# Final per-slot normalisation and destination indices moved from the Vector engine to GpSimd; expert owner values loaded ahead of the slot loops

A Trainium2 kernel in raw Bass, reviewed for correctness before it was run.

## The reference

~~~python
import numpy as np
import jax
import jax.numpy as jnp
def _softmax(x, axis=-1):
    return jax.nn.softmax(x, axis=axis)
def _gelu(x):
    return jax.nn.gelu(x, approximate=True)
def _silu(x):
    return jax.nn.silu(x)
def _sigmoid(x):
    return jax.nn.sigmoid(x)
def _layernorm(x, axis=-1, eps=1e-05):
    m = jnp.mean(x, axis=axis, keepdims=True)
    v = jnp.var(x, axis=axis, keepdims=True)
    return (x - m) / jnp.sqrt(v + eps)
def _scatter_add(tgt, idx, src, axis=0):
    return tgt.at[idx].add(src)
def _segment_sum(src, seg, n):
    return jax.ops.segment_sum(src, seg, n)
kernel_name = 'mk_sandwich_d1_jaxref_r8_326368'
def setup_inputs(seed: int=0):
    np.random.seed(seed)
    _w = jnp.asarray
    def _L0_attn_setup():
        import jax, jax.numpy as jnp
        import numpy as np
        NUM_HEADS = 16
        key = jax.random.key(seed)
        k1, k2, k3 = jax.random.split(key, 3)
        B, S, H = (2, 256, 256)
        x = jax.random.normal(k1, (B, S, H), dtype=jnp.float32)
        lim_qkv = (6.0 / (H + 3 * H)) ** 0.5
        lim_out = (6.0 / (H + H)) ** 0.5
        Wqkv = jax.random.uniform(k2, (3 * H, H), jnp.float32, -lim_qkv, lim_qkv)
        bqkv = jnp.zeros((3 * H,), jnp.float32)
        Wout = jax.random.uniform(k3, (H, H), jnp.float32, -lim_out, lim_out)
        bout = jnp.zeros((H,), jnp.float32)
        return {'x': x, 'Wqkv': Wqkv, 'bqkv': bqkv, 'Wout': Wout, 'bout': bout}
    _L0_attn_in = _L0_attn_setup()
    def _L0_ffn_setup():
        import jax, jax.numpy as jnp
        import numpy as np
        B, S, D, F, E, K = (2, 256, 256, 512, 8, 1)
        def _silu_mul(gu):
            g, u = jnp.split(gu, 2, axis=-1)
            return jax.nn.silu(g) * u
        def _moe_forward(hidden_states, router_w, w_gate_up, w_down, shared_gate_up, shared_down, top_k=K):
            b, s, d = hidden_states.shape
            x = hidden_states.reshape(-1, d)
            router_logits = x @ router_w.T
            topk_vals, topk_ids = jax.lax.top_k(router_logits, top_k)
            gate = jax.nn.sigmoid(topk_vals.astype(jnp.float32)).astype(x.dtype)
            xs = (x[:, None, :] * gate[:, :, None]).reshape(-1, d)
            ids_flat = topk_ids.reshape(-1)
            n_experts = w_gate_up.shape[0]
            def body(acc, inp):
                wg, wd, e = inp
                h = _silu_mul(xs @ wg)
                o = h @ wd
                mask = (ids_flat == e)[:, None]
                return (acc + jnp.where(mask, o, jnp.zeros((), o.dtype)), None)
            acc0 = jnp.zeros_like(xs)
            routed, _ = jax.lax.scan(body, acc0, (w_gate_up, w_down, jnp.arange(n_experts)))
            routed = routed.reshape(-1, top_k, d).sum(1)
            shared = _silu_mul(x @ shared_gate_up) @ shared_down
            return (routed + shared).reshape(b, s, d)
        key = jax.random.key(seed)
        ks = jax.random.split(key, 6)
        scale = 0.02
        return {'hidden_states': jax.random.normal(ks[0], (B, S, D), jnp.float32), 'router_w': jax.random.normal(ks[1], (E, D), jnp.float32) * scale, 'w_gate_up': jax.random.normal(ks[2], (E, D, 2 * F), jnp.float32) * scale, 'w_down': jax.random.normal(ks[3], (E, F, D), jnp.float32) * scale, 'shared_gate_up': jax.random.normal(ks[4], (D, 2 * F), jnp.float32) * scale, 'shared_down': jax.random.normal(ks[5], (F, D), jnp.float32) * scale}
    _L0_ffn_in = _L0_ffn_setup()
    _d = {'L0_attn_x': _L0_attn_in['x'], 'L0_attn_Wqkv': _L0_attn_in['Wqkv'], 'L0_attn_bqkv': _L0_attn_in['bqkv'], 'L0_attn_Wout': _L0_attn_in['Wout'], 'L0_attn_bout': _L0_attn_in['bout'], 'L0_ffn_router_w': _L0_ffn_in['router_w'], 'L0_ffn_w_gate_up': _L0_ffn_in['w_gate_up'], 'L0_ffn_w_down': _L0_ffn_in['w_down'], 'L0_ffn_shared_gate_up': _L0_ffn_in['shared_gate_up'], 'L0_ffn_shared_down': _L0_ffn_in['shared_down']}
    _x0 = _d['L0_attn_x']
    _d['L0_attn_x'] = jax.random.normal(jax.random.fold_in(jax.random.key(seed), 1), (2, 512, 256), dtype=_x0.dtype)
    del _x0
    return _d
def reference(L0_attn_x, L0_attn_Wqkv, L0_attn_bqkv, L0_attn_Wout, L0_attn_bout, L0_ffn_router_w, L0_ffn_w_gate_up, L0_ffn_w_down, L0_ffn_shared_gate_up, L0_ffn_shared_down):
    def _L0_attn_ref(x, Wqkv, bqkv, Wout, bout):
        import jax, jax.numpy as jnp
        import numpy as np
        NUM_HEADS = 16
        B, S, H = x.shape
        nh = NUM_HEADS
        hd = H // nh
        qkv = jnp.einsum('bsh,oh->bso', x, Wqkv) + bqkv
        q, k, v = jnp.split(qkv, 3, axis=-1)
        q = q.reshape(B, S, nh, hd).transpose(0, 2, 1, 3)
        k = k.reshape(B, S, nh, hd).transpose(0, 2, 1, 3)
        v = v.reshape(B, S, nh, hd).transpose(0, 2, 1, 3)
        scale = hd ** (-0.5)
        scores = jnp.einsum('bhqd,bhkd->bhqk', q, k) * scale
        causal = jnp.triu(jnp.ones((S, S), dtype=bool), k=1)
        scores = jnp.where(causal, -jnp.inf, scores)
        attn = jax.nn.softmax(scores, axis=-1)
        out = jnp.einsum('bhqk,bhkd->bhqd', attn, v)
        out = out.transpose(0, 2, 1, 3).reshape(B, S, H)
        return jnp.einsum('bsh,oh->bso', out, Wout) + bout
    def _L0_ffn_ref(hidden_states, router_w, w_gate_up, w_down, shared_gate_up, shared_down):
        import jax, jax.numpy as jnp
        import numpy as np
        B, S, D, F, E, K = (2, 256, 256, 512, 8, 1)
        def _silu_mul(gu):
            g, u = jnp.split(gu, 2, axis=-1)
            return jax.nn.silu(g) * u
        def _moe_forward(hidden_states, router_w, w_gate_up, w_down, shared_gate_up, shared_down, top_k=K):
            b, s, d = hidden_states.shape
            x = hidden_states.reshape(-1, d)
            router_logits = x @ router_w.T
            topk_vals, topk_ids = jax.lax.top_k(router_logits, top_k)
            gate = jax.nn.sigmoid(topk_vals.astype(jnp.float32)).astype(x.dtype)
            xs = (x[:, None, :] * gate[:, :, None]).reshape(-1, d)
            ids_flat = topk_ids.reshape(-1)
            n_experts = w_gate_up.shape[0]
            def body(acc, inp):
                wg, wd, e = inp
                h = _silu_mul(xs @ wg)
                o = h @ wd
                mask = (ids_flat == e)[:, None]
                return (acc + jnp.where(mask, o, jnp.zeros((), o.dtype)), None)
            acc0 = jnp.zeros_like(xs)
            routed, _ = jax.lax.scan(body, acc0, (w_gate_up, w_down, jnp.arange(n_experts)))
            routed = routed.reshape(-1, top_k, d).sum(1)
            shared = _silu_mul(x @ shared_gate_up) @ shared_down
            return (routed + shared).reshape(b, s, d)
        return _moe_forward(hidden_states, router_w, w_gate_up, w_down, shared_gate_up, shared_down)
    x = L0_attn_x
    x = x + _layernorm(_L0_attn_ref(_layernorm(x, axis=-1), L0_attn_Wqkv, L0_attn_bqkv, L0_attn_Wout, L0_attn_bout), axis=-1)
    x = x + _layernorm(_L0_ffn_ref(_layernorm(x, axis=-1), L0_ffn_router_w, L0_ffn_w_gate_up, L0_ffn_w_down, L0_ffn_shared_gate_up, L0_ffn_shared_down), axis=-1)
    return x
_drawn_inputs = setup_inputs
def setup_inputs(seed=0):
    import zlib
    import numpy as np
    out = dict(_drawn_inputs(seed))
    spreads = {'L0_attn_bqkv': (0.0, 0.1), 'L0_attn_bout': (0.0, 0.1)}
    factors = {}
    for name, (base, spread) in spreads.items():
        noise = np.random.default_rng([zlib.crc32(name.encode()), seed]).standard_normal(out[name].shape)
        drawn = base * np.exp(spread * noise) if base else spread * noise
        out[name] = jnp.asarray(drawn.astype(out[name].dtype))
    for name, factor in factors.items():
        out[name] = (out[name] * factor).astype(out[name].dtype)
    return out
~~~

## The kernel before

This version passed the check below.

Parts that the change does not touch are left out, as marked.

~~~python
from contextlib import ExitStack
import concourse.bass as bass
from concourse import mybir
ALU = mybir.AluOpType
ACT = mybir.ActivationFunctionType
AX = mybir.AxisListType
F32 = mybir.dt.float32
F32R = mybir.dt.float32r
BF16 = mybir.dt.bfloat16
U32 = mybir.dt.uint32
ENGINE = mybir.EngineType
P = 128
NEG = -1e30
EPS = 1e-5
class Banks:
    def __init__(self, units, n_first=0, first=()):
        self.names = [n for n, _ in units]
        self.index = {n: i for i, n in enumerate(self.names)}
        self.who = dict(units)
        self.banks = [first[i % len(first)] if i < n_first else (i - n_first) % 8 for i in range(len(units))]
    def bank(self, name):
        return self.banks[self.index[name]]
# ... lines 23 to 30 left out
def build_block(nc, x, Wqkv, bqkv, Wout, bout, router_w, w_gate_up, w_down, shared_gate_up, shared_down, out):
    NB, S, D = x.shape
    H, HD = 16, 16
    NT = NB * S // P
    TB = S // P
    KC = D // P
    E, _, F2 = w_gate_up.shape
    F = F2 // 2
    FC = F // P
    SLOTS = NT + E - 1
    NG = 4
    SCALE = float(HD) ** -0.5
    assert (D, HD, S, TB, KC, E, F) == (256, 16, 512, 4, 2, 8, 512)
    ctx = ExitStack()
    with ctx:
        def sem(name):
            return ctx.enter_context(nc.semaphore(name))
        BASE = 16544
        KB = 1024
        def at(name, shape, dt, offset):
            return nc.alloc_sbuf_tensor_at(name, shape, dt, offset=BASE + offset)
        ROW = 2 * D + 1
# ... lines 53 to 153 left out
        ps = ctx.enter_context(nc.psum_tensor("ps", [P, 8, 512], F32))
# ... lines 155 to 157 left out
        xs_dram = nc.dram_tensor("xs_dram", (SLOTS * P, ROW), F32).ap()
        ysh_dram = nc.dram_tensor("ysh_dram", (SLOTS * P, D), F32).ap()
# ... lines 160 to 244 left out
        GROUPS = NB * NG
        LAG = 3
        M_BANKS = 11
# ... lines 248 to 263 left out
        def m_before(n):
            same = [k for k in range(max(n - 6, 0), n) if m_bank(k) == m_bank(n)]
            return same[-1] if same else None
        def owner(s, engine):
            return nc.values_load(own_u[0:1, s:s + 1], engines=(engine,), min_val=0, max_val=E - 1,
                                  skip_runtime_bounds_check_because="own_u is clamped to 0..E-1 when it is written")
        def owned_half(e, half):
            return wgu_sb[:, bass.ds(e * (KC * F2), KC * F2)].rearrange("p (k n) -> p k n", k=KC)[:, :, F * half:F * half + F]
        MT_ORDER = [2 * (j % 2) + j // 2 for j in range(4)]
# ... lines 273 to 276 left out
        def _(sp):
# ... lines 278 to 283 left out
            for rows, width in ((xs_dram, ROW), (ysh_dram, D)):
                sp.dma_start(rows.rearrange("(s p) d -> p s d", p=P),
                             zero_sb[:, 0:width].unsqueeze(1).to_broadcast([P, SLOTS, width])).then_inc(slots_zeroed, 16)
            sp.wait_ge(prep_filled, len(prep_units))
            sp.wait_ge(prep_dve, prep.emptied("SK17", "D"))
# ... lines 289 to 318 left out
            def load_rows(s):
                if s >= 5:
                    sp.wait_ge(final_ready, s - 4)
                sp.dma_start(xin[:, s % 5, :], xs_dram[s * P:s * P + P, :]).then_inc(xin_loaded[s % 5], 16)
            def load_shared(s):
                if s >= 2:
# ... lines 325 to 337 left out
        def _(pool):
            steps = 0
            def step(ins):
                nonlocal steps
                steps += 1
                ins.then_inc(pool_step, 1)
            step(pool.memset(ident[:, :], 0.0))
            step(pool.memset(mhalf[:, :], -0.5))
            pool.memset(zero_sb[:, :], 0.0).then_inc(zero_ready, 1)
            pool.wait_ge(pool_step, steps)
            step(pool.affine_select(out=ident[:, :], in_=ident[:, :], compare_op=ALU.not_equal, fill=1.0,
                                    base=0, pattern=[[-1, P]], channel_multiplier=1))
            pool.wait_ge(pool_step, steps)
            pool.memset(k_ones[:, :], 0.0).then_inc(consts_ready, 1)
            norms = 0
            def rstd_of(tiles):
                nonlocal norms
                norms += 1
                pool.wait_ge(var_ready, norms)
                pool.tensor_tensor(rstd[:, tiles], var_e[:, tiles], mhalf[:, tiles], ALU.pow).then_inc(rstd_ready, 1)
            rstd_of(slice(0, TB))
            pool.iota(left_sb, [[-P, NT]], base=NT * P, channel_multiplier=-1,
                      allow_small_or_imprecise_dtypes=True).then_inc(consts_ready, 1)
# ... lines 361 to 364 left out
            step(pool.memset(v_sb[:, :, :, 16:32], 1.0))
            pool.wait_ge(pool_step, steps)
            sel_v = sel[:, :, :, :].rearrange("p m h (r x) -> p m (h r) x", r=2)
            for m, part in ((0, 0), (0, 2), (1, 1), (2, 0), (2, 1), (3, 2)):
# ... lines 369 to 379 left out
            for r in (48, 49):
                pool.wait_ge(pool_step, steps)
                step(pool.affine_select(out=k_ones[:, :], in_=k_ones[:, :], compare_op=ALU.not_equal, fill=1.0,
                                        base=-r, pattern=[[-64, 2]], channel_multiplier=1))
            pool.wait_ge(pool_step, steps)
            pool.memset(rmax[:, :, :], 0.0).then_inc(consts_ready, 1)
            rstd_of(slice(TB, 2 * TB))
            def causal(g, u):
                pool.wait_ge(exp_done, 5 * g + u + 1)
# ... lines 389 to 399 left out
            def shared_lo(n):
                for c in n:
# ... lines 402 to 405 left out
                    else:
                        o, r, h = (w[:, 2 * (c - 4):2 * (c - 4) + 2, :] for w in (sdn_lo, sdn_raw, sdn_hi))
                    pool.tensor_tensor(o, r, h.bitcast(F32), ALU.subtract).then_inc(sh_lo, 1)
            for s in range(LAG, GROUPS + LAG):
                for u in range(5):
                    causal(s - LAG, u)
                if s == GROUPS:
                    shared_lo([0, 1])
                    rstd_of(slice(0, TB))
                if s == GROUPS + 1:
                    shared_lo([2, 3])
                    rstd_of(slice(0, TB))
            shared_lo([4, 5])
            pool.wait_ge(o_filled, GROUPS)
            step(pool.memset(lt_b[:, :], 1.0))
            step(pool.memset(ones_b[:, :], 1.0))
            step(pool.memset(ones_e[:, :], 1.0))
            step(pool.iota(desc[:, :], [[-1, E]], base=E, channel_multiplier=0, allow_small_or_imprecise_dtypes=True))
            step(pool.iota(thr[:, :], [[P, E]], base=0, channel_multiplier=0, allow_small_or_imprecise_dtypes=True))
            step(pool.iota(slot_no[:, :], [[1, 16]], base=0, channel_multiplier=0, allow_small_or_imprecise_dtypes=True))
            pool.wait_ge(pool_step, steps)
            pool.affine_select(out=lt_b[:, :], in_=lt_b[:, :], compare_op=ALU.is_gt, fill=0.0, base=0,
                               pattern=[[1, P]], channel_multiplier=-1).then_inc(rconsts_ready, 1)
            rstd_of(slice(TB, 2 * TB))
            rstd_of(slice(TB, 2 * TB))
            pool.wait_ge(slots_zeroed, 32)
            pool.wait_ge(pos_ready, 1)
            for t in range(NT):
                pool.wait_ge(gated_ready, t + 1)
                pool.indirect_dma_start(xs_dram, bass.IndirectOffsetOnAxis(pos_u[:, t:t + 1], 0),
                                        row_sb[:, t, :], None).then_inc(scattered, 16)
            for t in range(NT):
                pool.wait_ge(post_act, post.emptied(f"DN{t // TB}{t % TB // 2}", "A"))
                pool.indirect_dma_start(ysh_dram, bass.IndirectOffsetOnAxis(pos_u[:, t:t + 1], 0),
                                        ysh_sb[:, t, :], None).then_inc(ysh_scattered, 16)
            out_rows = out.rearrange("b s d -> (b s) d")
            for s in range(SLOTS):
                rstd_of(slice(s % NT, s % NT + 1))
                pool.wait_ge(final_ready, s + 1)
                pool.indirect_dma_start(out_rows, bass.IndirectOffsetOnAxis(dest_u[:, s:s + 1], 0), ysl[:, s % 4, :], None,
                                        bounds_check=NT * P - 1, oob_is_err=False).then_inc(out_scattered[s % 4], 16)
            for i in range(4):
                pool.wait_ge(out_scattered[i], 16 * ((SLOTS - i + 3) // 4))
        @block.scalar
        def _(act):
            act.dma_start(wqkv_raw[:, :, :], Wqkv.rearrange("(r p) d -> p r d", p=P)).then_inc(w_loaded, 16)
            act.dma_start(wout_raw[:, :, :], Wout.rearrange("(r p) d -> p r d", p=P)).then_inc(w_loaded, 16)
            act.dma_start(rw_sb[0:E, :], router_w).then_inc(w_loaded, 16)
            act.dma_start(bqk_raw[0:4, :], bqkv[0:2 * D].rearrange("(m p) -> m p", p=P)).then_inc(w_loaded, 16)
            act.dma_start(bv_bc[:, :], row_broadcast(bqkv, 2 * D, D)).then_inc(bias_loaded, 16)
            def prep_unit(name, out_ap, in_ap, **kw):
                act.wait_ge(prep_filled, prep.filled(name))
                act.activation(out_ap, in_ap, ACT.Identity if kw else ACT.Copy, **kw).then_inc(prep_act, 1)
            wT_f = wT_hi[:, :, :].rearrange("p k n -> p (k n)")
            for i in range(3):
                prep_unit(f"W{i}", wT_f[:, 512 * i:512 * i + 512], ps[:, prep.bank(f"W{i}"), :])
            prep_unit("WO", woT_hi[:, :, :].rearrange("p k n -> p (k n)"), ps[:, prep.bank("WO"), :])
            act.wait_ge(prep_filled, prep.filled("RW"))
            act.activation(bqk[:, :], ps[:, prep.bank("RW"), KC * E:KC * E + 4], ACT.Copy).then_inc(bias_loaded, 1)
            prep_unit("RW", rwT_hi[:, :, :].rearrange("p k n -> p (k n)"), ps[:, prep.bank("RW"), 0:KC * E])
            act.wait_ge(bias_loaded, 17)
            for b in range(NB):
                for kc in range(KC):
                    prep_unit(f"X{b}{kc}", tT_hi[:, kc, S * b:S * b + S], ps[:, prep.bank(f"X{b}{kc}"), :])
                for mt in range(4):
# ... lines 471 to 554 left out
            shared_units(0, [1, 2, 3])
            shared_down(0)
            transposed_hi(1, "X")
            act.wait_ge(top_ready, 1)
            act.activation(gate[:, :], top[:, :], ACT.Sigmoid).then_inc(gate_ready, 1)
            shared_units(1, [0, 1, 2, 3])
            def slot_xT(s):
                if s >= 2:
                    act.wait_ge(post_filled, post.filled(f"u{s - 2}"))
                post_unit(f"xt{s}", xinT_hi[:, s % 2, :, :].rearrange("p k t -> p (k t)"),
                          ps[:, post.bank(f"xt{s}"), 0:KC * P])
            def slot_silu(s):
                if s >= 2:
                    act.wait_ge(post_dve, post.emptied(f"u{s - 2}", "D"))
                else:
                    act.wait_ge(post_dve, post.emptied(f"U1{FC - 2 + s}", "D"))
                post_unit(f"g{s}", silu_sb[:, s % 2, :], ps[:, post.bank(f"g{s}"), :], ACT.Silu)
            def slot_weights(s, e, half):
                act.wait_ge(post_filled, post.filled(f"{'gu'[half]}{s - 2}" if s >= 2 else f"U1{FC - 1}"))
                act.activation(wsl_hi[s % 2][:, :, F * half:F * half + F], owned_half(e, half), ACT.Copy) \
                    .then_inc(wsl_hi_ready, 1)
            def slot_hT(s):
                if s >= 2:
                    act.wait_ge(post_filled, post.filled(f"dn{s - 2}"))
                post_unit(f"ht{s}", rhT[:, s % 2, :, :].rearrange("p k t -> p (k t)"), ps[:, post.bank(f"ht{s}"), :])
            act.wait_ge(owner_ready, 1)
            act.wait_ge(wgu_loaded, 16 * E)
            for s in range(2):
                e = owner(s, ENGINE.Activation)
                slot_weights(s, e, 0)
                slot_weights(s, e, 1)
                if s == 0:
                    shared_down(1)
            slot_xT(0)
            slot_silu(0)
            slot_xT(1)
            for s in range(SLOTS):
                if s + 2 < SLOTS:
                    e = owner(s + 2, ENGINE.Activation)
                    slot_weights(s + 2, e, 0)
                if s + 1 < SLOTS:
                    slot_silu(s + 1)
                slot_hT(s)
                if s + 2 < SLOTS:
                    slot_xT(s + 2)
                    slot_weights(s + 2, e, 1)
        @block.vector
        def _(dve):
            steps = 0
            def step(ins):
                nonlocal steps
                steps += 1
                return ins.then_inc(dve_step, 1)
            def settle():
                dve.wait_ge(dve_step, steps)
            norms = 0
            def norm_stats(src, tiles):
                nonlocal norms
                for t in tiles:
                    step(dve.bn_stats(stats[:, t, :], src[:, t, :]))
                settle()
                for t in tiles:
                    step(dve.bn_aggr(mv[:, t, :], stats[:, t, :]))
                settle()
                lo, hi = tiles[0], tiles[-1] + 1
                dve.tensor_scalar(var_e[:, lo:hi], mv[:, lo:hi, 1], EPS, None, ALU.add).then_inc(var_ready, 1)
                norms += 1
            def norm_apply(dst, src, t):
                return dve.tensor_scalar(dst[:, t, :], src[:, t, :], mv[:, t, 0:1], rstd[:, t:t + 1],
                                         ALU.subtract, ALU.mult)
            def batch_tiles(b):
                return list(range(TB * b, TB * b + TB))
            def prep_lo(name, out_ap, hi_ap, n=512):
                dve.wait_ge(prep_act, prep.emptied(name, "A"))
                dve.tensor_tensor(out_ap, ps[:, prep.bank(name), 0:n], hi_ap, ALU.subtract).then_inc(prep_dve, 1)
            def first_norm(b):
                dve.wait_ge(x_loaded[b], 16)
                norm_stats(x_sb, batch_tiles(b))
                dve.wait_ge(rstd_ready, norms)
                for t in batch_tiles(b):
                    norm_apply(tok_sb, x_sb, t).then_inc(norm_ready, 1)
# ... lines 636 to 645 left out
            for b in range(NB):
# ... lines 647 to 650 left out
                for mt in range(4):
                    name = f"QK{b}{mt}"
                    dve.wait_ge(prep_act, prep.emptied(name, "A"))
                    dve.scalar_tensor_tensor(out=qk_lo[:, mt, :], in0=ps[:, prep.bank(name), :], scalar=bqk[:, mt:mt + 1],
                                             in1=qk_hi[:, mt, :].bitcast(F32), op0=ALU.add, op1=ALU.subtract) \
                        .then_inc(prep_dve, 1)
                for i in range(2):
                    name = f"V{b}{i}"
                    dve.wait_ge(prep_filled, prep.filled(name))
                    for n in range(2):
                        t = TB * b + 2 * i + n
                        ins = dve.tensor_tensor(v_sb[:, t, :, 0:HD],
                                                ps[:, prep.bank(name), D * n:D * n + D].rearrange("p (h d) -> p h d", d=HD),
                                                bv_bc[:, :].rearrange("p (h d) -> p h d", d=HD), ALU.add)
                    ins.then_inc(prep_dve, 1)
                dve.wait_ge(consts_ready, 3)
                for p in range(8):
# ... lines 668 to 673 left out
                    dve.tensor_scalar(k_op[b][1][:, p, :], ps[:, prep.bank(name), :], k_rows[:, 1:2], k_ones[:, 1:2],
                                      ALU.mult, ALU.add).then_inc(prep_dve, 1)
            dve.wait_ge(consts_ready, 3)
            def maxima(g, banks):
# ... lines 678 to 688 left out
            def max_lo(g):
                dve.wait_ge(mT_act, g + 1)
                dve.scalar_tensor_tensor(out=mT_lo[:, :], in0=t_ps[0:16, 0:P], scalar=-1.0,
                                         in1=mT_hi[:, :].bitcast(F32), op0=ALU.mult, op1=ALU.subtract) \
                    .then_inc(mT_dve, 1)
            def normalise(g):
                b, gi = divmod(g, NG)
                dve.wait_ge(o_filled, g + 1)
                blocks = t_ps.rearrange("p (q j c) -> p q j c", q=TB, j=4)
                settle()
                step(dve.reciprocal(orec[:, :].rearrange("p (q j) -> p q j", j=4), blocks[:, :, :, HD]))
                settle()
                dst = tok_sb[:, TB * b:TB * b + TB, 64 * gi:64 * gi + 64].rearrange("p q (j d) -> p q j d", d=HD)
                dve.tensor_tensor(dst, blocks[:, :, :, 0:HD],
                                  orec[:, :].rearrange("p (q j) -> p q j", j=4).unsqueeze(3).to_broadcast([P, TB, 4, HD]),
                                  ALU.mult).then_inc(o_normed, 1)
            def transposed_lo(b, name):
                for kc in range(KC):
                    unit = f"{name}{b}{kc}"
                    dve.wait_ge(post_act, post.emptied(unit, "A"))
                    dve.tensor_tensor(rowT_lo[b][:, kc, :], ps[:, post.bank(unit), :],
                                      rowT_hi[b][:, kc, :].bitcast(F32), ALU.subtract).then_inc(post_dve, 1)
            def projected(b):
                dve.wait_ge(bo_loaded, 16)
                for i in range(2):
# ... lines 714 to 716 left out
                    dve.tensor_tensor(tok_sb[:, t:t + 2, :], ps[:, post.bank(name), :].rearrange("p (t d) -> p t d", t=2),
                                      bo_bc[:, :].unsqueeze(1).to_broadcast([P, 2, D]), ALU.add).then_inc(post_dve, 1)
                dve.wait_ge(post_dve, post.emptied(f"OP{b}1", "D"))
                norm_stats(tok_sb, batch_tiles(b))
            def residual(b):
                dve.wait_ge(rstd_ready, norms)
                for t in batch_tiles(b):
                    step(norm_apply(tok_sb, tok_sb, t))
# ... lines 725 to 729 left out
            def second_norm(b):
                dve.wait_ge(rstd_ready, norms)
                for t in batch_tiles(b):
                    norm_apply(tok_sb, x_sb, t).then_inc(norm_ready, 1)
# ... lines 734 to 757 left out
            def shared_hidden(b, ft):
# ... lines 759 to 761 left out
                if ft >= 2 or b:
                    dve.wait_ge(hT_hi_ready, FC * b + ft - 1)
                    dve.wait_ge(hT_lo_ready, FC * b + ft - 1)
                dve.tensor_tensor(h_sb[:, ft % 2, :], ps[:, post.bank(name), :], silu_sb[:, ft % 2, :], ALU.mult) \
                    .then_inc(post_dve, 1)
            def shared_hidden_lo(b, ft):
                dve.wait_ge(hT_hi_ready, FC * b + ft + 1)
                dve.tensor_tensor(hT_lo[:, ft, :], h_sb[:, ft % 2, :], hT_hi[:, ft, :].bitcast(F32), ALU.subtract) \
                    .then_inc(hT_lo_ready, 1)
            def routing():
# ... lines 772 to 776 left out
                step(dve.tensor_tensor(hit[:, :, :], logits[:, :, :], top[:, :].unsqueeze(2).to_broadcast(e_bc), ALU.is_equal))
                settle()
                step(dve.tensor_tensor(hit[:, :, :], hit[:, :, :], desc[:, :].unsqueeze(1).to_broadcast(e_bc), ALU.mult))
                settle()
                step(dve.tensor_reduce(first[:, :], hit[:, :, :], AX.X, ALU.max))
                settle()
                step(dve.tensor_tensor(onehot[:, :, :], hit[:, :, :], first[:, :].unsqueeze(2).to_broadcast(e_bc), ALU.is_equal))
                settle()
                dve.tensor_copy(onehot_b[:, :, :], onehot[:, :, :]).then_inc(onehot_ready, 1)
            def slots():
# ... lines 787 to 790 left out
                step(dve.tensor_tensor(over[:, :, :], counts.unsqueeze(2).to_broadcast([P, E, E]),
                                       thr[:, :].unsqueeze(1).to_broadcast([P, E, E]), ALU.is_gt))
                settle()
                step(dve.tensor_reduce(n_tiles[:, :], over[:, :, :], AX.X, ALU.add))
                settle()
                step(dve.tensor_tensor_scan(ends[:, :], ones_e[:, :], n_tiles[:, :], 0.0, ALU.mult, ALU.add))
                settle()
                step(dve.tensor_tensor(base_t[:, :], ends[:, :], n_tiles[:, :], ALU.subtract))
                settle()
                dve.scalar_tensor_tensor(out=where[:, :, :], in0=base_t[:, :].unsqueeze(1).to_broadcast([P, NT, E]),
                                         scalar=float(P), in1=ranks, op0=ALU.mult, op1=ALU.add).then_inc(post_dve, 1)
                dve.wait_ge(post_dve, post.emptied("RK", "D"))
                step(dve.tensor_tensor(where[:, :, :], where[:, :, :], onehot[:, :, :], ALU.mult))
                settle()
                step(dve.tensor_reduce(pos_f[:, :], where[:, :, :], AX.X, ALU.add))
                settle()
                dve.tensor_copy(pos_u[:, :], pos_f[:, :]).then_inc(pos_ready, 1)
                step(dve.tensor_tensor(past[:, :, :], ends[:, :].unsqueeze(1).to_broadcast([P, 16, E]),
                                       slot_no[:, :].unsqueeze(2).to_broadcast([P, 16, E]), ALU.is_le))
                settle()
                step(dve.tensor_reduce(own_f[:, :], past[:, :, :], AX.X, ALU.add))
                settle()
                dve.tensor_scalar(own_u[:, :], own_f[:, :], float(E - 1), None, ALU.min).then_inc(owner_ready, 1)
                dve.wait_ge(gate_ready, 1)
                for t in range(NT):
                    dve.tensor_scalar(tok_sb[:, t, :], tok_sb[:, t, :], gate[:, t:t + 1], None, ALU.mult) \
                        .then_inc(gated_ready, 1)
            def shared_units(b, fts):
# ... lines 819 to 828 left out
            projected(1)
            shared_units(0, [2])
            residual(1)
            shared_units(0, [3])
            second_norm(1)
            transposed_lo(1, "X")
            take_logits(1)
            routing()
            shared_units(1, [0])
            slots()
            shared_units(1, [1, 2, 3])
            def slot_mul(s):
                name = f"u{s}"
                dve.wait_ge(post_filled, post.filled(name))
                dve.wait_ge(post_act, post.emptied(f"g{s}", "A"))
                if s >= 2:
                    dve.wait_ge(post_filled, post.filled(f"ht{s - 2}"))
                else:
                    dve.wait_ge(hT_lo_ready, NB * FC)
                dve.tensor_tensor(h_sb[:, s % 2, :], ps[:, post.bank(name), :], silu_sb[:, s % 2, :], ALU.mult) \
                    .then_inc(post_dve, 1)
            def take_output(s):
                i, y = s % NT, ysl[:, s % 4, :]
                if s == 0:
                    dve.wait_ge(scattered, 16 * NT)
                if s >= 4:
                    dve.wait_ge(out_scattered[s % 4], 16 * (s // 4))
                dve.wait_ge(xin_loaded[s % 5], 16 * (s // 5 + 1))
                dve.tensor_scalar(dest_u[:, s:s + 1], xin[:, s % 5, 2 * D:ROW], -1.0, float(NT * P), ALU.mult, ALU.add)
                dve.wait_ge(ysh_loaded[s % 2], 16 * (s // 2 + 1))
                dve.wait_ge(post_filled, post.filled(f"dn{s}"))
                dve.tensor_tensor(y, ps[:, post.bank(f"dn{s}"), 0:D], ysh_in[:, s % 2, :], ALU.add).then_inc(post_dve, 1)
                dve.wait_ge(post_dve, post.emptied(f"dn{s}", "D"))
                step(dve.bn_stats(stats[:, i, :], y))
                settle()
                step(dve.bn_aggr(mv[:, i, :], stats[:, i, :]))
                settle()
                dve.tensor_scalar(var_e[:, i:i + 1], mv[:, i, 1:2], EPS, None, ALU.add).then_inc(var_ready, 1)
            def finish(s):
                i, y = s % NT, ysl[:, s % 4, :]
                dve.wait_ge(rstd_ready, norms + s + 1)
                step(dve.tensor_scalar(y, y, mv[:, i, 0:1], rstd[:, i:i + 1], ALU.subtract, ALU.mult))
                settle()
                dve.tensor_tensor(y, y, xin[:, s % 5, 0:D], ALU.add).then_inc(final_ready, 1)
            def slot_xT_lo(s):
                if s >= 2:
                    dve.wait_ge(post_filled, post.filled(f"u{s - 2}"))
                name = f"xt{s}"
                dve.wait_ge(post_act, post.emptied(name, "A"))
                dve.tensor_tensor(xinT_lo[:, s % 2, :, :].rearrange("p k t -> p (k t)"), ps[:, post.bank(name), 0:KC * P],
                                  xinT_hi[:, s % 2, :, :].rearrange("p k t -> p (k t)").bitcast(F32), ALU.subtract) \
                    .then_inc(post_dve, 1)
            def slot_weights_lo(s, e, half):
                cols = slice(F * half, F * half + F)
                dve.wait_ge(wsl_hi_ready, 2 * s + half + 1)
                dve.tensor_tensor(wsl_lo[s % 2][:, :, cols], owned_half(e, half),
                                  wsl_hi[s % 2][:, :, cols].bitcast(F32), ALU.subtract).then_inc(wsl_lo_ready, 1)
            dve.wait_ge(wgu_loaded, 16 * E)
            dve.wait_ge(owner_ready, 1)
            for s in range(2):
                e = owner(s, ENGINE.DVE)
                slot_weights_lo(s, e, 0)
                slot_weights_lo(s, e, 1)
                if s == 0:
                    slot_xT_lo(0)
            slot_mul(0)
            slot_xT_lo(1)
            for s in range(SLOTS):
                if s >= 1:
                    take_output(s - 1)
                if s + 2 < SLOTS:
                    e = owner(s + 2, ENGINE.DVE)
                    slot_weights_lo(s + 2, e, 0)
                    slot_xT_lo(s + 2)
                if s >= 1:
                    finish(s - 1)
                if s + 1 < SLOTS:
                    slot_mul(s + 1)
                if s + 2 < SLOTS:
                    slot_weights_lo(s + 2, e, 1)
            take_output(SLOTS - 1)
            finish(SLOTS - 1)
        @block.tensor
        def _(pe):
            def mm(o, lhsT, rhs, start, stop):
                return pe.matmul(o, lhsT, rhs, start=start, stop=stop)
            def split_mm(o, pairs, start=True, stop=True):
                n, total = 0, 3 * len(pairs)
                for (a_hi, a_lo), (b_hi, b_lo) in pairs:
                    for a, c in ((a_hi, b_hi), (a_hi, b_lo), (a_lo, b_hi)):
                        last = mm(o, a, c, start and n == 0, stop and n == total - 1)
                        n += 1
                return last
            def enter_prep(name):
                prev = prep.before(name)
                if prev:
                    for engine, s in (("A", prep_act), ("D", prep_dve)):
                        if engine in prep.who[prev]:
                            pe.wait_ge(s, prep.emptied(prev, engine))
                return ps[:, prep.bank(name), :]
            pe.wait_ge(consts_ready, 1)
            pe.wait_ge(w_loaded, 64)
            for w in range(3):
                bank = enter_prep(f"W{w}")
                for i in range(4):
                    kc, r = divmod(4 * w + i, 6)
                    last = pe.transpose(bank[:, P * i:P * i + P], wqkv_raw[:, r, kc * P:kc * P + P], ident[:, :])
                last.then_inc(prep_filled, 1)
            bank = enter_prep("WO")
# ... lines 938 to 946 left out
            def hl(hi, lo, *index):
                return hi[index], lo[index]
            every = slice(None)
            for b in range(NB):
                toks = slice(S * b, S * b + S)
                pe.wait_ge(norm_ready, TB * (b + 1))
                for kc in range(KC):
# ... lines 954 to 957 left out
                for mt in range(4):
                    bank = enter_prep(f"QK{b}{mt}")
                    pe.wait_ge(prep_dve, prep.emptied(f"X{b}1", "D"))
                    split_mm(bank, [(hl(wT_hi, wT_lo, every, kc, slice(mt * P, mt * P + P)),
                                     hl(tT_hi, tT_lo, every, kc, toks)) for kc in range(KC)]).then_inc(prep_filled, 1)
                for i in range(2):
                    bank = enter_prep(f"V{b}{i}")
                    for n in range(2):
                        t = TB * b + 2 * i + n
                        last = split_mm(bank[:, D * n:D * n + D],
                                        [(hl(tT_hi, tT_lo, every, kc, slice(t * P, t * P + P)),
                                          hl(wT_hi, wT_lo, every, kc, slice(2 * D, 3 * D))) for kc in range(KC)])
                    last.then_inc(prep_filled, 1)
                pe.wait_ge(consts_ready, 3)
# ... lines 972 to 998 left out
            def st_scores(g, u):
# ... lines 1000 to 1009 left out
                for k, (j, kt, i, c) in enumerate(plan):
# ... lines 1011 to 1013 left out
                    last = mm(st_ps[n % 2][:, i, c:c + w], k_op[b][j % 2][:, pair, kt * P:kt * P + P],
                              q_op[b][:, pair, kt * P:S], i not in opened, closes)
                    opened.add(i)
                last.then_inc(st_filled, 1)
            def pv(g, kt, units):
# ... lines 1019 to 1124 left out
            def hidden(b, fts):
                for ft in fts:
                    for name, c in ((f"G{b}{ft}", ft * P), (f"U{b}{ft}", F + ft * P)):
                        bank = enter_post(name)
                        split_mm(bank, [(hl(sgu_hi, sgu_lo, every, kc, slice(c, c + P)),
                                         hl(rowT_hi[b], rowT_lo[b], every, kc, every))
                                        for kc in range(KC)]).then_inc(post_filled, 1)
            def down(b):
                for i in range(2):
                    bank = enter_post(f"DN{b}{i}")
                    pe.wait_ge(hT_lo_ready, FC * (b + 1))
                    for n in range(2):
                        c = P * (2 * i + n)
                        last = split_mm(bank[:, D * n:D * n + D],
                                        [(hl(hT_hi, hT_lo, every, ft, slice(c, c + P)),
                                          hl(sdn_hi, sdn_lo, every, ft, every)) for ft in range(FC)])
                    last.then_inc(post_filled, 1)
# ... lines 1142 to 1160 left out
            def slot_xT(s):
                bank = enter_post(f"xt{s}")
                pe.wait_ge(xin_loaded[s % 5], 16 * (s // 5 + 1))
                for kc in range(KC):
                    last = pe.transpose(bank[:, P * kc:P * kc + P], xin[:, s % 5, D + kc * P:D + kc * P + P], ident[:, :])
                last.then_inc(post_filled, 1)
            def slot_half(s, half):
                name = f"{'gu'[half]}{s}"
                bank = enter_post(name)
                pe.wait_ge(post_dve, post.emptied(f"xt{s}", "D"))
                pe.wait_ge(wsl_lo_ready, 2 * s + half + 1)
                split_mm(bank, [(hl(xinT_hi, xinT_lo, every, s % 2, kc, every),
                                 hl(wsl_hi[s % 2], wsl_lo[s % 2], every, kc, slice(F * half, F * half + F)))
                                for kc in range(KC)]).then_inc(post_filled, 1)
            def slot_hT(s):
                bank = enter_post(f"ht{s}")
                pe.wait_ge(post_dve, post.emptied(f"u{s}", "D"))
                for k in range(FC):
                    last = pe.transpose(bank[:, P * k:P * k + P], h_sb[:, s % 2, P * k:P * k + P], ident[:, :])
                last.then_inc(post_filled, 1)
            def slot_down(s, e):
                bank = enter_post(f"dn{s}")
                pe.wait_ge(post_act, post.emptied(f"ht{s}", "A"))
                for k in range(FC):
                    last = mm(bank[:, 0:D], rhT[:, s % 2, k, :],
                              wdn_sb[:, bass.ds(e * (FC * D) + k * D, D)], k == 0, k == FC - 1)
                last.then_inc(post_filled, 1)
            slot_xT(0)
            slot_half(0, 0)
            slot_half(0, 1)
            slot_xT(1)
            for s in range(SLOTS):
                if s + 1 < SLOTS:
                    slot_half(s + 1, 0)
                slot_hT(s)
                if s + 2 < SLOTS:
                    slot_xT(s + 2)
                if s + 1 < SLOTS:
                    slot_half(s + 1, 1)
                slot_down(s, owner(s, ENGINE.PE))
INPUTS = ["L0_attn_x", "L0_attn_Wqkv", "L0_attn_bqkv", "L0_attn_Wout", "L0_attn_bout", "L0_ffn_router_w",
          "L0_ffn_w_gate_up", "L0_ffn_w_down", "L0_ffn_shared_gate_up", "L0_ffn_shared_down"]
def kernel(**inputs):
    import numpy as np
    import concourse.bacc as bacc
    from concourse.bass_utils import run_bass_kernel_spmd
    nc = bacc.Bacc("TRN2", target_bir_lowering=False, num_devices=1)
    arrays, args = {}, []
    for name in INPUTS:
        a = np.ascontiguousarray(inputs[name])
        arrays[name] = a
        args.append(nc.dram_tensor(name, a.shape, mybir.dt.from_np(a.dtype), kind="ExternalInput").ap())
    out = nc.dram_tensor("out", inputs["L0_attn_x"].shape, F32, kind="ExternalOutput").ap()
    build_block(nc, *args, out)
    r = run_bass_kernel_spmd(nc, [arrays], core_ids=[0])
    return r.results[0]["out"]
~~~

## The change

The Vector engine carries most of the work in the routed slot loop. The change gives GpSimd the tail of every slot: the destination row index, the layernorm apply and the residual add, just before the scatter that it already issues. The Vector engine then no longer stalls on `rstd_ready` in the middle of the loop. The fifteen expert ids are also read into registers once per engine before the loops, so that no register load sits on the path of a slot.

~~~diff
--- before.py
+++ after.py
@@ -439,9 +439,16 @@
                 pool.indirect_dma_start(ysh_dram, bass.IndirectOffsetOnAxis(pos_u[:, t:t + 1], 0),
                                         ysh_sb[:, t, :], None).then_inc(ysh_scattered, 16)
             out_rows = out.rearrange("b s d -> (b s) d")
             for s in range(SLOTS):
-                rstd_of(slice(s % NT, s % NT + 1))
+                i, y, rows = s % NT, ysl[:, s % 4, :], xin[:, s % 5, :]
+                pool.wait_ge(xin_loaded[s % 5], 16 * (s // 5 + 1))
+                step(pool.tensor_scalar(dest_u[:, s:s + 1], rows[:, 2 * D:ROW], -1.0, float(NT * P), ALU.mult, ALU.add))
+                rstd_of(slice(i, i + 1))
+                pool.wait_ge(rstd_ready, norms)
+                step(pool.tensor_scalar(y, y, mv[:, i, 0:1], rstd[:, i:i + 1], ALU.subtract, ALU.mult))
+                pool.wait_ge(pool_step, steps)
+                pool.tensor_tensor(y, y, rows[:, 0:D], ALU.add).then_inc(final_ready, 1)
                 pool.wait_ge(final_ready, s + 1)
                 pool.indirect_dma_start(out_rows, bass.IndirectOffsetOnAxis(dest_u[:, s:s + 1], 0), ysl[:, s % 4, :], None,
                                         bounds_check=NT * P - 1, oob_is_err=False).then_inc(out_scattered[s % 4], 16)
             for i in range(4):
@@ -578,10 +585,11 @@
                     act.wait_ge(post_filled, post.filled(f"dn{s - 2}"))
                 post_unit(f"ht{s}", rhT[:, s % 2, :, :].rearrange("p k t -> p (k t)"), ps[:, post.bank(f"ht{s}"), :])
             act.wait_ge(owner_ready, 1)
             act.wait_ge(wgu_loaded, 16 * E)
+            owners = [owner(s, ENGINE.Activation) for s in range(SLOTS)]
             for s in range(2):
-                e = owner(s, ENGINE.Activation)
+                e = owners[s]
                 slot_weights(s, e, 0)
                 slot_weights(s, e, 1)
                 if s == 0:
                     shared_down(1)
@@ -589,9 +597,9 @@
             slot_silu(0)
             slot_xT(1)
             for s in range(SLOTS):
                 if s + 2 < SLOTS:
-                    e = owner(s + 2, ENGINE.Activation)
+                    e = owners[s + 2]
                     slot_weights(s + 2, e, 0)
                 if s + 1 < SLOTS:
                     slot_silu(s + 1)
                 slot_hT(s)
@@ -852,10 +860,8 @@
                 if s == 0:
                     dve.wait_ge(scattered, 16 * NT)
                 if s >= 4:
                     dve.wait_ge(out_scattered[s % 4], 16 * (s // 4))
-                dve.wait_ge(xin_loaded[s % 5], 16 * (s // 5 + 1))
-                dve.tensor_scalar(dest_u[:, s:s + 1], xin[:, s % 5, 2 * D:ROW], -1.0, float(NT * P), ALU.mult, ALU.add)
                 dve.wait_ge(ysh_loaded[s % 2], 16 * (s // 2 + 1))
                 dve.wait_ge(post_filled, post.filled(f"dn{s}"))
                 dve.tensor_tensor(y, ps[:, post.bank(f"dn{s}"), 0:D], ysh_in[:, s % 2, :], ALU.add).then_inc(post_dve, 1)
                 dve.wait_ge(post_dve, post.emptied(f"dn{s}", "D"))
@@ -863,14 +869,8 @@
                 settle()
                 step(dve.bn_aggr(mv[:, i, :], stats[:, i, :]))
                 settle()
                 dve.tensor_scalar(var_e[:, i:i + 1], mv[:, i, 1:2], EPS, None, ALU.add).then_inc(var_ready, 1)
-            def finish(s):
-                i, y = s % NT, ysl[:, s % 4, :]
-                dve.wait_ge(rstd_ready, norms + s + 1)
-                step(dve.tensor_scalar(y, y, mv[:, i, 0:1], rstd[:, i:i + 1], ALU.subtract, ALU.mult))
-                settle()
-                dve.tensor_tensor(y, y, xin[:, s % 5, 0:D], ALU.add).then_inc(final_ready, 1)
             def slot_xT_lo(s):
                 if s >= 2:
                     dve.wait_ge(post_filled, post.filled(f"u{s - 2}"))
                 name = f"xt{s}"
@@ -884,10 +884,11 @@
                 dve.tensor_tensor(wsl_lo[s % 2][:, :, cols], owned_half(e, half),
                                   wsl_hi[s % 2][:, :, cols].bitcast(F32), ALU.subtract).then_inc(wsl_lo_ready, 1)
             dve.wait_ge(wgu_loaded, 16 * E)
             dve.wait_ge(owner_ready, 1)
+            owners = [owner(s, ENGINE.DVE) for s in range(SLOTS)]
             for s in range(2):
-                e = owner(s, ENGINE.DVE)
+                e = owners[s]
                 slot_weights_lo(s, e, 0)
                 slot_weights_lo(s, e, 1)
                 if s == 0:
                     slot_xT_lo(0)
@@ -896,19 +897,16 @@
             for s in range(SLOTS):
                 if s >= 1:
                     take_output(s - 1)
                 if s + 2 < SLOTS:
-                    e = owner(s + 2, ENGINE.DVE)
+                    e = owners[s + 2]
                     slot_weights_lo(s + 2, e, 0)
                     slot_xT_lo(s + 2)
-                if s >= 1:
-                    finish(s - 1)
                 if s + 1 < SLOTS:
                     slot_mul(s + 1)
                 if s + 2 < SLOTS:
                     slot_weights_lo(s + 2, e, 1)
             take_output(SLOTS - 1)
-            finish(SLOTS - 1)
         @block.tensor
         def _(pe):
             def mm(o, lhsT, rhs, start, stop):
                 return pe.matmul(o, lhsT, rhs, start=start, stop=stop)
@@ -1184,8 +1182,9 @@
                 for k in range(FC):
                     last = mm(bank[:, 0:D], rhT[:, s % 2, k, :],
                               wdn_sb[:, bass.ds(e * (FC * D) + k * D, D)], k == 0, k == FC - 1)
                 last.then_inc(post_filled, 1)
+            owners = [owner(s, ENGINE.PE) for s in range(SLOTS)]
             slot_xT(0)
             slot_half(0, 0)
             slot_half(0, 1)
             slot_xT(1)
@@ -1196,9 +1195,9 @@
                 if s + 2 < SLOTS:
                     slot_xT(s + 2)
                 if s + 1 < SLOTS:
                     slot_half(s + 1, 1)
-                slot_down(s, owner(s, ENGINE.PE))
+                slot_down(s, owners[s])
 INPUTS = ["L0_attn_x", "L0_attn_Wqkv", "L0_attn_bqkv", "L0_attn_Wout", "L0_attn_bout", "L0_ffn_router_w",
           "L0_ffn_w_gate_up", "L0_ffn_w_down", "L0_ffn_shared_gate_up", "L0_ffn_shared_down"]
 def kernel(**inputs):
     import numpy as np
~~~

## The check

The check is the build for the chip, then a run in the instruction-level simulator with its race detector on. The run must end, and the outputs must be finite and agree with the reference within bounds. The ways it can end:

A. it passes
B. a data race: two accesses to the same memory (SBUF, PSUM or DRAM) that nothing orders, a PSUM bank conflict among them
C. a semaphore race: a wait that different increments can meet, or an increment or clear that is not ordered with a wait and can change what the wait sees
D. deadlock or hang: instructions wait on each other for ever, whether the build finds the cycle, the simulator stops, or the run times out
E. NaN or inf turns up in an output or on the way
F. wrong values: finite, but they differ from the reference by more than the check allows
G. a read of memory that was never written or still holds another tile's data, or an access out of bounds
H. the build refuses the kernel: no space, an operand or instruction that the hardware rules do not allow, or a check of the builder such as low-precision accumulation
I. the chip stops the program with an error

## The review, before the run

Sizes: NT = 8 and SLOTS = 15. `ysl` has 4 buffers, `xin` 5, and `mv`, `var_e` and `rstd` have 8 columns.

**Handover from DVE to Pool (`y`, `mv`, `var_e`).** DVE writes `y` and waits for `post_dve`. It then runs `bn_stats` and `bn_aggr` with a `settle()` after each, and only then issues the `var_e` write that increments `var_ready`. Pool's `rstd_of` waits `var_ready` at 7+s. That matches six earlier norms on both engines plus one per slot. When the wait passes, `y` and `mv` are complete and `bn_stats` has read `y`, so Pool may overwrite `y`.

**Ordering inside Pool.** Program order is not relied on between Pool instructions, so every dependence here needs a wait or an explicit drain.
- `rstd` is covered by `pool.wait_ge(rstd_ready, norms)`, and `norms` has already been advanced by the call.
- The in-place scale is covered by `pool.wait_ge(pool_step, steps)`. That wait also covers the `dest_u` step, because it asks for the total.
- The residual add is covered by `final_ready` at s+1 before the scatter reads `ysl` and `dest_u`.

**DVE running ahead.** DVE no longer waits on `rstd_ready` per slot, so `var_ready` can run several counts ahead. All its increments come from DVE in program order, and a ≥ wait stays sound. Column reuse: DVE rewrites `mv[:, i]` and `var_e[:, i]` at slot s+8. Before that it waits `out_scattered[s % 4]`, which proves that scatter s+4 is complete. That scatter follows Pool's final for s+4, and so its reads for slot s. `ysl` reuse at s+4 is covered by the same wait.

**`xin` reuse.** SP waits `final_ready` at s-4 before `load_rows(s)`, meaning slot s-5 is finished. Pool's index read precedes its `pool_step` wait, and the residual read is the incrementing instruction itself. PE's transposes of slot s-5 precede `dn{s-5}`, which DVE waited on before `var_ready`. `xin_loaded[s % 5]` therefore has one load in flight; Pool's target 16·(s//5+1) is right.

**The `scattered` wait.** It stays on DVE, while `dest_u` moved to Pool. Pool waits `xin_loaded` first. The row load cannot validly read `xs_dram` before the scatters land, though that SP wait is in an omitted part. Pool is also past `DN11` by then, so shared-phase buffers are dead. `dest_u` columns are distinct per slot.

**Deadlock.** Pool's final for s needs `xin(s)` and `take_output(s)`. `xin(s)` needs final s-5, and `take_output(s)` needs scatter s-4. All edges point backwards. DVE lost waits and gained none.

**Early owner loads.** ACT and DVE load after `owner_ready`. On PE the load now precedes `slot_half`, so the implied order through `wsl_lo_ready` no longer helps. An explicit wait may be in the omitted lines. Even without one, `down(1)` must run before `slot_xT(0)`, and it waits `hT_lo_ready` at 8. DVE reaches that count only in `shared_units(1, [1, 2, 3])`, after `slots()` wrote `own_u`. Fifteen columns are read from a 16-wide calculation clamped to 7.

**Register pressure.** Fifteen owner values are now live per engine instead of one at a time, plus offset temporaries. No limit is shown; this is a modest build risk.

**Operand rules.** Pool touches only SBUF here. `tensor_scalar` takes fp32 [P,1] pointers of one dtype. The index `-1.0*x + 1024` is exact in fp32 before conversion to uint32, and an empty row still gives 1024, which the bounds check drops. The remaining doubt is whether Pool takes the fp32-to-uint32 two-op form.

**Numerics.** Same operations in the same order, in fp32.

**Final drain.** The four closing `out_scattered` waits are unchanged and count 4, 4, 4 and 3 scatters.

Least trusted place: the early `owners` list on PE, for its ordering and its registers.

Chances: A 82%, B 5%, C 2%, D 2%, E 1%, F 2%, G 1%, H 4%, I 1%.

Forecast: A

## The result

The version passed the check.

## Which parts matter

Each of these was run through the same check:

- the change without its part at lines 443 to 443 (from `rstd_of(slice(s % NT, s % NT + 1))`) of the kernel before: deadlocked ("DeadlockException: Deadlock detected! / simulate(): machine quiescent with 11 timeline(s) still parked — deadlock: /   core 0 I-1118: parked on SemWait { wait: SyncWait { sync_type: semaphore, id: 135, ant_name: Some("post_filled"), wait_mode: sem_ge_imm, wait_value: Some(57), wait_reg: None }, receive_overhead_ns: 8 }")
- the change without its part at lines 582 to 593 (from `for s in range(2):`) of the kernel before: passed the check
- the change without its part at lines 856 to 872 (from `dve.wait_ge(xin_loaded[s % 5], 16 * (s // 5 + 1))`) of the kernel before: failed with a data race ("RaceCondition: Single-core race (core 0) / WRITE(dest_u_141) without proper synchronization with prior op WRITE(dest_u_141) which is Pool instruction #105, but this WRITE is only synchronized with Pool instructions through #88. / Prior Instruction I-515 :  PL TensorScalarPtr wait:S[xin_loaded0]>=16 out=[dt.uint32@dest_u_141_set:[[16, 128], [1, 1]]] in=[dt.float32@xin_69_set+512:[[2565, 128], [1, 1]], -1, 1024] op0=AluOpType.mult reverse0=False op1=AluOpType.add reverse1=False apply_transpose=False is_tensor_scalar_addr=False is_scalar_tensor_tensor=False")

## Why

The change moves three operations of each slot from DVE to Pool and keeps a wait for each dependence of those operations traced below, whether it crosses engines or follows one Pool instruction with another.

**The chain through `y`, `mv` and `rstd`.** On DVE, `take_output(s)` writes `y`, waits `post_dve`, settles after `bn_stats` and `bn_aggr`, and only then writes `var_e` with `.then_inc(var_ready, 1)`. Pool makes six `rstd_of` calls before the slot loop, so slot s waits for 7+s. It then reads `rstd` behind `pool.wait_ge(rstd_ready, norms)`, scales `y`, and waits `pool.wait_ge(pool_step, steps)` before the residual add. That total also covers the `dest_u` write. The scatter follows `final_ready` at s+1. Leaving out a `pool_step` or `rstd_ready` wait would leave a Pool result ordered by program order alone; not run.

**One producer for `final_ready`.** The run without the Pool part deadlocked. In that version Pool's code order is `rstd_of(...)`, then `pool.wait_ge(final_ready, s + 1)`, then the scatter. `finish` is no longer called, so nothing increments `final_ready`.

On SP, `sp.wait_ge(final_ready, s - 4)` stands before the row load from slot 5 on. On PE, `slot_xT(5)` waits for that load before its transposes can increment `post_filled`. Pool and SP therefore wait for an increment that no engine issues, PE waits for SP, and `post_filled` stops rising. The printed wait, `post_filled` at 57, fits a consumer further down this chain. The text names neither its engine nor its unit.

**One writer for `dest_u`.** With the DVE lines kept, the run failed with a race on `dest_u_141`. The prior write waits `xin_loaded0` at 16, and 16·(s//5+1) on index 0 equals 16 only at s = 0. Pool and DVE were both writing the column, and the later write was synchronised only with Pool instructions through #88, not #105. The removal is therefore needed for ordering, although both engines would compute the same number.

**Reuse of buffers.** DVE no longer waits `rstd_ready` per slot, so it can run ahead. `ysl` is held by `out_scattered[s % 4]` at 16·(s//4). The same wait protects the eight columns of `mv` and `var_e`: `take_output(8)` needs 32 on `out_scattered[0]`, so slots 0 and 4 have been scattered, and Pool's reads for slot 0 came earlier. Waiting one scatter fewer would let DVE write `y` while a scatter may still read it; not run.

**`xin`.** The residual add is itself the instruction that increments `final_ready`, and the index read is covered by the earlier `pool_step` wait. SP therefore reloads a buffer only after both Pool reads. An increment on the scaling step instead would free `xin` before the residual is read; not run.

**Owner values.** The run that kept the old ACT form passed, so hoisting on ACT is neither needed nor harmful for this check. The full version builds with fifteen values read ahead on each of three engines. The DVE and PE hoists were not run alone.

**Not settled.** The lines shown do not tell which wait orders PE's early read of `own_u`. They also do not show the SP wait that puts the row loads after the scatters into `xs_dram`. The clean run of the race detector says that both held in that run.

## On a chip

No run on a chip is shown, so correct results there are inferred from the waits in the code. The Trainium skill's "GPSIMD Engine Reference" says that consecutive Pool instructions are not a barrier between Q7 cores; the new Pool steps have explicit waits for this. The same page puts two-input elementwise work on GpSimd at about half the Vector engine's speed and has the two share SBUF interfaces, so any gain in time is open.

## The review in hindsight

The forecast was right. The deciding step was to trace the handover in both directions: `var_ready` at 7+s towards Pool, and `out_scattered[s % 4]` back to DVE. The review asked what still protected `mv` and `var_e` once DVE had lost its per-slot `rstd_ready` wait, and answered with the scatter of slot s+4.

Its deadlock argument, "All edges point backwards", also holds. The left-out run shows how much hangs on Pool's new `final_ready` increment, which the review used without stressing that it is now the only one.

The doubt whether Pool takes the two-op form from fp32 to uint32 was closed by the build. The race text even prints that instruction as `PL TensorScalarPtr` with a `dt.uint32` output. The place trusted least, PE's early `owners` list, did no harm, and the argument given for it, through `hT_lo_ready` at 8, agrees with the printed lines, although the call of `down(1)` is in an omitted part. No real flaw stands out.

## What to carry to other kernels

When work moves from one engine to another, move its semaphore increments and delete the old writer in the same change. The runs above show two failures otherwise: a wait nobody can meet, and two engines writing one buffer unordered. Then list every wait that the old engine lost, and find for each reused buffer the remaining wait that still covers it, with counts. On GpSimd, put a wait between a producer and a consumer even when both are Pool instructions.
